# A change to a kernel

A Trainium2 kernel in raw Bass. Each change is traced through the code before it is run; then its result is given, and at the end why.

## The inputs

From the reference program:

~~~python
kernel_name = 'mk_gnn_resnorm_d1_gnn_r8_d41a4d'
_drawn_inputs = setup_inputs
def setup_inputs(seed: int=0):
    np.random.seed(seed)
    _w = jnp.asarray
    def _rec_inputs():
        import jax
        import jax.numpy as jnp
        _gk = jax.random.key(seed)
        x = -0.0001978 + 0.9998 * jax.random.normal(jax.random.fold_in(_gk, 1), (12500, 64), jnp.float32)
        _s = jax.random.randint(jax.random.fold_in(_gk, 2), (100000,), 0, 12500, jnp.int32)
        _d = jax.random.randint(jax.random.fold_in(_gk, 3), (100000,), 0, 12500, jnp.int32)
        _loop = jnp.arange(12500, dtype=jnp.int32)
        src = jnp.concatenate([_s, _d, _loop])
        dst = jnp.concatenate([_d, _s, _loop])
        _o = jnp.argsort(dst, stable=True)
        src = src[_o]
        dst = dst[_o]
        edge_attr_64 = 5.93493e-05 + 1.00006 * jax.random.normal(jax.random.fold_in(_gk, 11), (212500, 64), jnp.float32)
        return (x, src, dst, edge_attr_64)
    x, src, dst, edge_attr_64 = _rec_inputs()
    def _L0_gnn_setup():
        import jax, jax.numpy as jnp
        import numpy as np
        N = 12500
        E = 150000
        D = 64
        def leaky_relu(x, slope=0.2):
            return jnp.where(x >= 0, x, slope * x)
        key = jax.random.key(seed)
        ks = jax.random.split(key, 10)
        indices = jax.random.randint(ks[0], (2, E), 0, N, dtype=jnp.int64)
        features = jax.random.normal(ks[1], (N, D), dtype=jnp.float32)
        e_r = jax.random.normal(ks[2], (E, D), dtype=jnp.float32)
        s = 1.0 / np.sqrt(D)
        W1_w = jax.random.normal(ks[3], (D, D), dtype=jnp.float32) * s
        W1_b = jax.random.normal(ks[4], (D,), dtype=jnp.float32) * s
        W2_w = jax.random.normal(ks[5], (D, D), dtype=jnp.float32) * s
        W2_b = jax.random.normal(ks[6], (D,), dtype=jnp.float32) * s
        Watt_w = jax.random.normal(ks[7], (D, D), dtype=jnp.float32) * s
        Watt_b = jax.random.normal(ks[8], (D,), dtype=jnp.float32) * s
        return {'indices': indices, 'features': features, 'e_r': e_r, 'num_nodes': N, 'W1_w': W1_w, 'W1_b': W1_b, 'W2_w': W2_w, 'W2_b': W2_b, 'Watt_w': Watt_w, 'Watt_b': Watt_b}
    _L0_gnn_all = _L0_gnn_setup()
    _L0_gnn_in = {k: v for k, v in _L0_gnn_all.items() if k in ('W1_w', 'W1_b', 'W2_w', 'W2_b', 'Watt_w', 'Watt_b')}
    del _L0_gnn_all
    return {'x': x, 'src': src, 'dst': dst, 'edge_attr_64': edge_attr_64, 'L0_gnn_W1_w': _L0_gnn_in['W1_w'], 'L0_gnn_W1_b': _L0_gnn_in['W1_b'], 'L0_gnn_W2_w': _L0_gnn_in['W2_w'], 'L0_gnn_W2_b': _L0_gnn_in['W2_b'], 'L0_gnn_Watt_w': _L0_gnn_in['Watt_w'], 'L0_gnn_Watt_b': _L0_gnn_in['Watt_b']}
def setup_inputs(seed=0):
    import zlib
    import numpy as np
    out = dict(_drawn_inputs(seed))
    spreads = {}
    factors = {'L0_gnn_Watt_b': 4.767}
    for name, (base, spread) in spreads.items():
        noise = np.random.default_rng([zlib.crc32(name.encode()), seed]).standard_normal(out[name].shape)
        drawn = base * np.exp(spread * noise) if base else spread * noise
        out[name] = jnp.asarray(drawn.astype(out[name].dtype))
    for name, factor in factors.items():
        out[name] = (out[name] * factor).astype(out[name].dtype)
    return out
~~~

## The kernel

This version passes the check below. Parts that the changes do not touch are left out, as marked.

~~~python
from collections import namedtuple
from contextlib import ExitStack
import concourse.bass as bass
from concourse import mybir
ALU = mybir.AluOpType
ACT = mybir.ActivationFunctionType
AX = mybir.AxisListType
F32 = mybir.dt.float32
BF16 = mybir.dt.bfloat16
I32 = mybir.dt.int32
P = 128
MAIN = 17
TAIL = 2
TILES = MAIN + TAIL
CHUNK = 4
BUFS = 4
SEARCH_ROW = 1700
STEP = 8
PIECES = 4
MASKED = float(2 ** 100)
FAR = MASKED
LOWEST = -3.0e38
SLOPE = 0.2
EPS_ALPHA = 1e-9
EPS_NORM = 1e-5
Block = namedtuple("Block", "n four two fours twos known")
def at_block(turn, k):
    return Block(turn * BUFS + k, k % BUFS, k % 2, turn + k // BUFS, turn * 2 + k // 2, isinstance(turn, int))
def gnn_layer(nc, x, src, dst, edge_attr, w1, b1, w2, b2, watt, batt, out):
    N, D = x.shape
    E, = src.shape
    BLOCKS = (N + P - 1) // P
    LAST = BLOCKS - 1
    LAST_NODES = N - LAST * P
    WINDOW = TILES * P
    ROWS = E // SEARCH_ROW
    CHUNKS = [range(a, min(a + CHUNK, TILES)) for a in range(0, TILES, CHUNK)]
    NC = len(CHUNKS)
    PIECE_CHUNKS = [range(a, min(a + 2, NC)) for a in range(0, NC, 2)]
    NP = len(PIECE_CHUNKS)
    ROW = (2 + TAIL) * P
    SUMS = 3 * (D + 1)
    STEPS = [range(a, min(a + STEP, BLOCKS)) for a in range(0, BLOCKS, STEP)]
    ROW_STEP, FIRST_STEP, WINDOW_STEP = 0, 11, 12
    LAG = 13
    PIECE = STEP * (len(STEPS) // PIECES)
    TURNS = (BLOCKS - 2) // BUFS
    EARLY = LAST - 4
    DEVIATED = [(0, EARLY), (EARLY, LAST), (LAST, BLOCKS)]
    POOLED = [(0, EARLY // 2), (EARLY // 2, EARLY)]
    NORMED = [(EARLY, LAST), (LAST, BLOCKS)]
    SCALE = D ** -0.5
    LANES = ROWS
    STATE = D + 2
# ... lines 55 to 58 left out
    with ExitStack() as ctx:
        def sb(name, shape, dt=F32):
            return ctx.enter_context(nc.sbuf_tensor(name, shape, dt))
        def bank(name, dt=F32):
            return ctx.enter_context(nc.psum_tensor(name, [P, 512 * 4 // mybir.dt.size(dt)], dt))
        def sem(name):
            return ctx.enter_context(nc.semaphore(name))
        def by_chunk(name):
            return [sem(f"{name}_{c}") for c in range(NC)]
        def by_piece(name):
            return [sem(f"{name}_{p}") for p in range(NP)]
        table = nc.dram_tensor("table", (N, 2 * D), F32, kind="Internal").ap()
        state = nc.dram_tensor("state", (BLOCKS * P + P, STATE), F32, kind="Internal").ap()
# ... lines 72 to 108 left out
        start_row = sb("start_row", [1, P])
        count_row = sb("count_row", [1, P])
        start_i = sb("start_i", [1, P], I32)
        count_i = sb("count_i", [1, P], I32)
        src_i = [sb(f"src_i{k}", [P, TILES], I32) for k in range(BUFS)]
        dst_i = [sb(f"dst_i{k}", [P, TILES], I32) for k in range(BUFS)]
        edge = [sb(f"edge{k}", [P, TILES, D]) for k in range(2)]
        got = [sb(f"got{k}", [P, TILES, 2 * D + 1]) for k in range(BUFS)]
        row_i = [sb(f"row_i{k}", [1, ROW], I32) for k in range(2)]
        hot = [sb(f"hot{k}", [P, TILES, P], BF16) for k in range(BUFS)]
        hotT = [sb(f"hotT{k}", [P, TILES, P], BF16) for k in range(2)]
        raw = [sb(f"raw{k}", [P, TILES]) for k in range(2)]
        base = sb("base", [P, 1])
# ... lines 122 to 161 left out
        def part(width, dt=F32):
            taken[0] += width
            return spare[0:LANES, 2 * (taken[0] - width):2 * taken[0]].bitcast(dt)
# ... lines 165 to 183 left out
        consts = sem("consts")
# ... lines 185 to 187 left out
        x_set = sem("x_set")
# ... lines 189 to 209 left out
        h_sb = sem("h_sb")
        part_done = [sem(f"part_done{k}") for k in range(3)]
        rest_done = [sem(f"rest_done{k}") for k in range(2)]
        table_out = sem("table_out")
        h3_ready = sem("h3_ready")
        index_in = [sem(f"index_in{k}") for k in range(BUFS)]
        edge_in = [sem(f"edge_in{k}") for k in range(2)]
        gathered = [[sem(f"gathered{k}_{c}") for c in range(NC)] for k in range(BUFS)]
        row_in = [sem(f"row_in{k}") for k in range(2)]
        hot_built = by_chunk("hot_built")
        hot_ps = by_piece("hot_ps")
        hot_sb = by_piece("hot_sb")
        hd_ready = by_piece("hd_ready")
        added = by_chunk("added")
        tanh_done = by_chunk("tanh_done")
        scored = by_chunk("scored")
# ... lines 226 to 233 left out
        weighted = by_piece("weighted")
# ... lines 235 to 265 left out
        def pipeline(e, step):
            def turn(t, k):
                step(*(at_block(t, k + j) for j in (-3, -2, -1, 0, 1, 2)))
            for k in range(-1, BUFS):
                turn(0, k)
            with e.Fori(1, TURNS) as t:
                for k in range(BUFS):
                    turn(t, k)
            for k in range(TURNS * BUFS, BLOCKS + 3):
                turn(0, k)
        def exists(b):
            return not b.known or 0 <= b.n < BLOCKS
        def follows(b, n):
            return not b.known or b.n >= n
        def cols(c):
            return CHUNKS[c][0], CHUNKS[c][-1] + 1
        def piece(p):
            return CHUNKS[PIECE_CHUNKS[p][0]][0], CHUNKS[PIECE_CHUNKS[p][-1]][-1] + 1
        def expanded(g):
            k = g % (2 * CHUNK)
            return ps_hd[g // (2 * CHUNK)][:, k * D:(k + 1) * D]
        def node_rows(t, b, a, z):
            if b.known:
                return t[:, b.n, a:z]
            return t[:, bass.ds(b.n, 1), a:z].rearrange("p a d -> p (a d)")
        def h_rest(s, part):
            n = len(STEPS[s])
            return hrest[part][s % 2][:, 0:n * D].rearrange("p (b d) -> p b d", d=D)
        def normalise(e, a, z, centred, normed, count):
            y = hx[:, a:z, 0:D]
            e.tensor_tensor(y, y, stats[:, a:z, 0:1].to_broadcast([P, z - a, D]), ALU.subtract).then_inc(centred, 1)
            e.wait_ge(centred, count)
            e.tensor_tensor(y, y, rstd[:, a:z].rearrange("p (b a) -> p b a", a=1).to_broadcast([P, z - a, D]),
                            ALU.mult).then_inc(normed, 1)
        def is_general(e):
            e.wait_ge(windows_ready, 1)
            return e.value_load(general_i[0:1, 0:1], min_val=0, max_val=2 * E) > 0
        def piece_blocks(e, body):
            for k in range(PIECES):
                a, z = k * PIECE, (k + 1) * PIECE if k < PIECES - 1 else BLOCKS
                with e.Fori(0, z - a) as i:
                    body(Block(i + a, 0, 0, 0, 0, False), k, i)
        @block.sync
        def _(sp):
            def load_x(k):
                a, z = k * PIECE, (k + 1) * PIECE if k < PIECES - 1 else LAST
                sp.dma_start(x_piece[k][:, 0:z - a, :], x[a * P:z * P, :].rearrange("(b p) d -> p b d", p=P))\
                    .then_inc(x_in[k], 16)
            load_x(0)
            sp.wait_ge(consts, 2)
            for k in range(2):
                sp.dma_start(watt2[k * D:(k + 1) * D, k * D:(k + 1) * D], watt).then_inc(watt_in, 16)
# ... lines 318 to 320 left out
            sp.dma_start(next_first[0:ROWS - 1, :], dst.rearrange("(r c) -> r c", r=ROWS)[1:ROWS, 0:1],
                         allow_slow_non_contiguous=True).then_inc(next_in, 16)
            for k in range(1, PIECES):
                load_x(k)
            sp.dma_start(x_piece[PIECES - 1][0:LAST_NODES, LAST - (PIECES - 1) * PIECE, :], x[LAST * P:N, :]).then_inc(x_in[PIECES - 1], 16)
            sp.dma_start(w12[:, 0, :], w1).then_inc(w12_in, 16)
            sp.dma_start(w12[:, 1, :], w2).then_inc(w12_in, 16)
# ... lines 328 to 330 left out
            for s, blocks in enumerate(STEPS):
                sp.wait_ge(x_set, min(s // (PIECE // STEP), PIECES - 1) + 1)
                sp.wait_ge(h_sb, s + 1)
                a, z = blocks[0], min(blocks[-1] + 1, LAST)
                sp.dma_start(table[a * P:z * P, :].rearrange("(b p) d -> p b d", p=P), hx[:, a:z, :])\
                    .then_inc(table_out, 16)
            sp.dma_start(table[LAST * P:N, :], hx[0:LAST_NODES, LAST, :]).then_inc(table_out, 16)
            def first_edge(b):
                return sp.value_load(start_i[0:1, b.n:b.n + 1] if b.known else start_i[0:1, bass.ds(b.n, 1)],
                                     min_val=0, max_val=E - WINDOW)
            def load_indices(b, o):
                for tile, vector in ((src_i[b.four], src), (dst_i[b.four], dst)):
                    sp.dma_start(tile[:, 0:MAIN], vector[bass.ds(o, MAIN * P)].rearrange("(p g) -> p g", g=MAIN))\
                        .then_inc(index_in[b.four], 16)
                    sp.dma_start(tile[:, MAIN:TILES],
                                 vector[bass.ds(o + MAIN * P, TAIL * P)].rearrange("(g p) -> p g", p=P),
                                 allow_slow_non_contiguous=True).then_inc(index_in[b.four], 16)
            def load_edges(b, o):
                sp.dma_start(edge[b.two][:, 0:MAIN, :],
                             edge_attr[bass.ds(o, MAIN * P), :].rearrange("(p g) d -> p g d", g=MAIN))\
                    .then_inc(edge_in[b.two], 16)
                sp.dma_start(edge[b.two][:, MAIN:TILES, :],
                             edge_attr[bass.ds(o + MAIN * P, TAIL * P), :].rearrange("(g p) d -> p g d", p=P))\
                    .then_inc(edge_in[b.two], 16)
            def load_row(b, o):
                ends = dst[bass.ds(o, MAIN * P)].rearrange("(a p g) -> a p g", a=1, g=MAIN)[:, :, 0:MAIN:MAIN - 1]
                sp.dma_start(row_i[b.two][:, 0:2 * P].rearrange("a (p e) -> a p e", e=2), ends,
                             allow_slow_non_contiguous=True).then_inc(row_in[b.two], 16)
                sp.dma_start(row_i[b.two][:, 2 * P:ROW],
                             dst[bass.ds(o + MAIN * P, TAIL * P)].rearrange("(a n) -> a n", a=1))\
                    .then_inc(row_in[b.two], 16)
            def step(third, before, prev, b, nxt, ahead):
                if not exists(b):
                    return
                edges_at = first_edge(b)
                indices_at = first_edge(ahead) if exists(ahead) else None
                if follows(b, 2):
                    sp.wait_ge(scored[NC - 1], b.n - 1)
                    sp.wait_ge(ids_set, b.n - 1)
                load_edges(b, edges_at)
                load_row(b, edges_at)
                if exists(ahead):
                    load_indices(ahead, indices_at)
            def general_tile(t):
                sp.wait_ge(g_put, (t + 1) * 16)
                sp.dma_start(g_edge, edge_attr.rearrange("(p c) d -> p c d", p=LANES)[:, bass.ds(t, 1), :]
                             .rearrange("p c d -> p (c d)")).then_inc(g_in[0], 16)
                for k, tile, vector in ((1, g_src, src), (2, g_dst, dst)):
                    sp.dma_start(tile, vector.rearrange("(p c) -> p c", p=LANES)[:, bass.ds(t, 1)],
                                 allow_slow_non_contiguous=True).then_inc(g_in[k], 16)
            with sp.If(is_general(sp)):
                with sp.Fori(0, E // LANES) as t:
                    general_tile(t)
                sp.wait_ge(g_put, (E // LANES + 1) * 16)
                for k in range(PIECES):
                    a, z = k * PIECE, (k + 1) * PIECE if k < PIECES - 1 else BLOCKS
                    sp.dma_start(state_piece[k][:, 0:z - a, :],
                                 state[a * P:z * P, :].rearrange("(b p) d -> p b d", p=P)).then_inc(g_back, 16)
            with sp.Else():
                for n in range(2):
                    load_indices(at_block(0, n), first_edge(at_block(0, n)))
                pipeline(sp, step)
            def store(a, z):
                sp.dma_start(out[a * P:z * P, :].rearrange("(b p) d -> p b d", p=P), hx[:, a:z, 0:D])\
                    .then_inc(stored, 16)
            for k, (a, z) in enumerate(POOLED):
                sp.wait_ge(pool_normed, k + 1)
                store(a, z)
# ... lines 399 to 404 left out
        def _(pool):
            pool.memset(watt2[:, :], 0.0).then_inc(consts, 1)
            pool.memset(x_piece[PIECES - 1][:, LAST - (PIECES - 1) * PIECE, :], 0.0).then_inc(consts, 1)
            pool.iota(bound_row_i[:, :], pattern=[[P, P]], base=0, channel_multiplier=0).then_inc(consts, 1)
            pool.iota(bound_i[:, :], pattern=[[0, 1]], base=0, channel_multiplier=P).then_inc(consts, 1)
            pool.memset(ident[:, :], 0.0).then_inc(consts, 1)
            pool.wait_ge(consts, 5)
            pool.affine_select(out=ident[:, :], in_=ident[:, :], compare_op=ALU.not_equal, fill=1.0,
                               base=0, pattern=[[-1, P]], channel_multiplier=1).then_inc(consts, 1)
            pool.iota(iota_i[:, :], pattern=[[1, P]], base=0, channel_multiplier=0).then_inc(consts, 1)
            for k in range(BUFS):
                pool.memset(got[k][:, MAIN:TILES, 0:2 * D], 0.0).then_inc(consts, 1)
            def place_x(k):
                pool.wait_ge(x_in[k], 16 if k < PIECES - 1 else 32)
                a, z = k * PIECE, (k + 1) * PIECE if k < PIECES - 1 else BLOCKS
                pool.tensor_copy(hx[:, a:z, D:2 * D], x_piece[k][:, 0:z - a, :]).then_inc(x_set, 1)
            place_x(0)
            pool.wait_ge(row_ready, 1)
            pool.indirect_dma_start(rows_i[0:BLOCKS + 1, :], None, dst.rearrange("(r c) -> r c", r=ROWS),
                                    bass.IndirectOffsetOnAxis(ap=row_idx[0:BLOCKS + 1, :], axis=0),
                                    bounds_check=ROWS - 1, oob_is_err=True).then_inc(rows_got, 16)
            for k in range(1, PIECES):
                place_x(k)
            pool.wait_ge(x_set, PIECES)
            pool.wait_ge(consts, 11)
            pool.wait_ge(table_out, 16 * (len(STEPS) + 1))
            pool.wait_ge(xT_ps, len(STEPS))
            def gather(third, before, prev, b, nxt, ahead):
                if not exists(b):
                    return
                if follows(b, BUFS):
                    pool.wait_ge(weighted[0], b.n - (BUFS - 1))
                pool.wait_ge(index_in[b.four], (b.fours + 1) * 64)
                n = pool.value_load(count_i[0:1, b.n:b.n + 1] if b.known else count_i[0:1, bass.ds(b.n, 1)],
                                    min_val=0, max_val=E)
                for c, tiles in enumerate(CHUNKS):
                    if c in (2, 4) and follows(b, BUFS):
                        pool.wait_ge(consts, 11)
                        pool.wait_ge(weighted[c // 2], b.n - (BUFS - 1))
                    for g in tiles:
                        def rows():
                            pool.indirect_dma_start(got[b.four][:, g, 0:2 * D], None, table,
                                                    bass.IndirectOffsetOnAxis(ap=src_i[b.four][:, g:g + 1], axis=0),
                                                    bounds_check=N - 1, oob_is_err=True)\
                                .then_inc(gathered[b.four][c], 16)
                        if g < MAIN:
                            rows()
                        else:
                            with pool.If(n > g * P):
                                rows()
                            with pool.Else():
                                pool.inc_swdge_sem([gathered[b.four][c]], [16], mode="add")
            def general_tile(t):
                def rows(k, tile, source, index):
                    pool.indirect_dma_start(tile, None, source, bass.IndirectOffsetOnAxis(ap=index, axis=0),
                                            bounds_check=source.shape[0] - 1, oob_is_err=True).then_inc(g_got[k], 16)
                loads, tiles = pool.to_reg((t + 1) * 16), pool.to_reg(t + 1)
                pool.wait_ge(consts, 11)
                pool.wait_ge(g_in[1], loads)
                pool.wait_ge(g_in[2], loads)
                rows(0, g_source, table, g_src)
                rows(1, g_target, table, g_dst)
                rows(2, g_old, state, g_dst)
                pool.wait_ge(consts, 11)
                pool.wait_ge(g_new_done, tiles)
                pool.indirect_dma_start(state, bass.IndirectOffsetOnAxis(ap=g_to, axis=0), g_new, None,
                                        bounds_check=state.shape[0] - 1, oob_is_err=True).then_inc(g_put, 16)
            with pool.If(is_general(pool)):
                pool.memset(g_lower, 1.0).then_inc(g_lower_set, 1)
# ... lines 474 to 478 left out
                pool.dma_start(state.rearrange("(p c) d -> p c d", p=P),
                               state_piece[0][:, 0:1, :].to_broadcast([P, BLOCKS + 1, STATE])).then_inc(g_put, 16)
                pool.wait_ge(g_put, 16)
                with pool.Fori(0, E // LANES) as t:
# ... lines 483 to 489 left out
        def _(act):
            act.wait_ge(w_ps, 1)
            act.activation(watt2T[:, :], ps_misc[:, 0:P], ACT.Copy).then_inc(w_sb, 1)
            def copy_xT(s):
                n = len(STEPS[s]) * D
                act.wait_ge(xT_ps, s + 1)
                if s >= 2:
                    act.wait_ge(h_ps, s - 1)
                act.activation(xT[s % 2][:, 0:n], ps_hd[s % 2][:, 0:n], ACT.Copy).then_inc(xT_sb, 1)
            def split_h(s, part):
                a, z = STEPS[s][0], STEPS[s][-1] + 1
                if part == 0:
                    act.wait_ge(h_sb, s + 1)
                    h, scale = hx[:, a:z, 0:D], SCALE
                else:
                    act.wait_ge(rest_done[part - 1], s + 1)
                    h, scale = h_rest(s, part - 1), 1.0
                act.activation(h3[:, a:z, part, :], h, ACT.Copy, scale=scale).then_inc(part_done[part], 1)
# ... lines 508 to 518 left out
            def copy_hot(b, p):
                a, z = piece(p)
                act.wait_ge(hot_ps[p], b.n + 1)
                if follows(b, 2):
                    act.wait_ge(hd_ready[p], b.n - 1)
                ps = ps_hot[(b.two + p) % 2][:, 0:(z - a) * P].rearrange("p (g e) -> p g e", e=P)
                act.activation(hotT[b.two][:, a:z, :], ps, ACT.Copy).then_inc(hot_sb[p], 1)
            def tanh(b, c):
                a, z = cols(c)
                act.wait_ge(added[c], b.n + 1)
                act.activation(edge[b.two][:, a:z, :], edge[b.two][:, a:z, :], ACT.Tanh).then_inc(tanh_done[c], 1)
            def set_ids(b):
                act.wait_ge(index_in[b.four], (b.fours + 1) * 64)
                if follows(b, 1):
                    act.wait_ge(arg_done, b.n)
                ids = dst_i[b.four][:, 0:MAIN]
                act.activation(here[:, :], ids, ACT.Copy, scale=FAR)
                act.activation(away[:, :], ids, ACT.Copy, scale=-FAR).then_inc(here_set, 1)
                act.wait_ge(here_set, b.n + 1)
                act.activation(from_first[:, :], ids, ACT.Identity, bias=here[:, 0:1], scale=-FAR)
                act.activation(from_last[:, :], ids, ACT.Identity, bias=away[:, MAIN - 1:MAIN], scale=FAR)
                act.wait_ge(row_in[b.two], (b.twos + 1) * 32)
                act.activation(row_here[:, :], row_i[b.two][:, :], ACT.Copy, scale=FAR).then_inc(ids_set, 1)
            def weigh(b):
                act.wait_ge(arg_done, b.n + 1)
                act.activation(weight[:, :], arg[:, :], ACT.Exp).then_inc(weights_done, 1)
            def split(b, k, p):
                a, z = piece(p)
                if k == 0:
                    act.wait_ge(weighted[p], b.n + 1)
                    if p == 0 and follows(b, 1):
                        act.wait_ge(summed, b.n)
# ... lines 551 to 553 left out
            def copy_sum_prod(b):
                act.wait_ge(spT_ps, b.n + 1)
                act.activation(sum_prodT[:, :], m_spT, ACT.Copy).then_inc(spT_sb, 1)
            def deviations(k):
                a, z = DEVIATED[k]
                act.wait_ge(y_done, z)
                act.activation(std[:, a:z], stats[:, a:z, 1], ACT.Sqrt, bias=eps_col[:, 0:1]).then_inc(std_ready, 1)
            def step(third, before, prev, b, nxt, ahead):
                if exists(b):
                    tanh(b, 0)
                    tanh(b, 1)
                if exists(nxt):
                    copy_hot(nxt, 0)
                if exists(prev):
                    weigh(prev)
                if exists(b):
                    tanh(b, 2)
                if exists(nxt):
                    copy_hot(nxt, 1)
                    copy_hot(nxt, 2)
                if exists(prev):
                    for p in range(NP):
                        split(prev, 0, p)
                if exists(b):
                    tanh(b, 3)
                if exists(prev):
                    for p in range(NP):
                        split(prev, 1, p)
                if exists(b):
                    tanh(b, 4)
                    set_ids(b)
                if exists(before):
                    copy_sum_prod(before)
                if b.known and b.n == LAST:
                    deviations(0)
            def general_tile(t):
                act.wait_ge(g_added, t + 1)
                act.activation(g_edge, g_edge, ACT.Tanh).then_inc(g_tanh_done, 1)
                act.wait_ge(g_args, t + 1)
                act.activation(g_prob, g_arg, ACT.Exp)
                act.activation(g_keep, g_fade, ACT.Exp).then_inc(g_exps, 1)
# ... lines 595 to 605 left out
        def _(pe):
            pe.wait_ge(consts, 6)
            pe.wait_ge(watt_in, 32)
            pe.transpose(ps_misc[:, 0:P], watt2[:, :], ident[:, :]).then_inc(w_ps, 1)
            def transpose_x(s):
                if s % (PIECE // STEP) == 0 and s // (PIECE // STEP) < PIECES:
                    k = s // (PIECE // STEP)
                    pe.wait_ge(x_in[k], 16 if k < PIECES - 1 else 32)
                if s >= 2:
                    pe.wait_ge(xT_sb, s - 1)
# ... lines 616 to 622 left out
            def project(s):
                pe.wait_ge(xT_sb, s + 1)
                if s >= 2:
                    pe.wait_ge(h_sb, s - 1)
                for k in range(0, len(STEPS[s]), 2):
                    last = pe.matmul(ps_sc[s % 2][:, k * D:(k + 2) * D], xT[s % 2][:, k * D:(k + 2) * D],
                                     watt2T[:, :], start=True, stop=True)
                last.then_inc(h_ps, 1)
# ... lines 631 to 702 left out
            def transpose_sum_prod(b):
                pe.wait_ge(sp_done, b.n + 1)
                pe.transpose(m_spT, sum_prod[:, :], ident[:, :]).then_inc(spT_ps, 1)
            def dense(b):
                pe.wait_ge(spT_sb, b.n + 1)
                pe.matmul(a_out, sum_prodT[:, :], w12T[:, :], start=True, stop=True).then_inc(out_ps, 1)
# ... lines 709 to 711 left out
            def step(third, before, prev, b, nxt, ahead):
                if exists(third):
                    dense(third)
                if exists(b):
                    expand(b, 0)
                if exists(prev):
                    lay_rows(prev)
                if exists(b):
                    expand(b, 1)
                    expand(b, 2)
                if exists(prev):
                    lay_back(prev)
                if exists(before):
                    for p in range(NP):
                        sum_edges(before, p)
                if exists(nxt):
                    for p in range(NP):
                        transpose_hot(nxt, p)
                if exists(before):
                    transpose_sum_prod(before)
            def general_tile(t):
                pe.wait_ge(g_wide, t + 1)
                pe.transpose(ps_hd[0][0:LANES, 0:LANES], g_dst_wide, ident[0:LANES, 0:LANES])
                pe.transpose(ps_hd[1][0:LANES, 0:LANES], g_score_wide, ident[0:LANES, 0:LANES])\
                    .then_inc(g_wide_ps, 1)
                pe.wait_ge(g_sent_done, t + 1)
                pe.matmul(ps_sc[0][0:LANES, 0:D + 1], g_same, g_sent, start=True, stop=True).then_inc(g_sums_ps, 1)
            def general_block(b, k, i):
                pe.matmul(a_sum[:, 0:D + 1], ident[:, :], state_piece[k][:, bass.ds(i, 1), 0:D + 1].rearrange("p a d -> p (a d)"),
                          start=True, stop=True).then_inc(summed, 1)
                transpose_sum_prod(b)
                dense(b)
                pe.wait_ge(own["z1"], b.n + 1)
# ... lines 745 to 752 left out
        def _(dve):
            done = [0]
            def link(ins):
                done[0] += 1
                ins.then_inc(dve_c, 1)
                dve.wait_ge(dve_c, done[0])
# ... lines 759 to 781 left out
            BOUNDS = BLOCKS + 1
            def pick_rows():
                dve.wait_ge(row_ps, 1)
                link(dve.tensor_scalar(row_f[0:BOUNDS, :], ps_acc[0:BOUNDS, 0:1], float(ROWS - 1), None, ALU.min))
                dve.tensor_copy(row_idx[0:BOUNDS, :], row_f[0:BOUNDS, :]).then_inc(row_ready, 1)
            def find_first():
                dve.wait_ge(rows_got, 16)
                link(dve.tensor_scalar(below[0:BOUNDS, :], rows_i[0:BOUNDS, :], bound[0:BOUNDS, 0:1], None,
                                       ALU.is_lt))
                link(dve.tensor_reduce(below_n[0:BOUNDS, :], below[0:BOUNDS, :], AX.X, ALU.add))
                dve.scalar_tensor_tensor(out=first[0:BOUNDS, :], in0=row_f[0:BOUNDS, :], scalar=float(SEARCH_ROW),
                                         in1=below_n[0:BOUNDS, :], op0=ALU.mult, op1=ALU.add)\
                    .then_inc(first_ready, 1)
# ... lines 795 to 805 left out
            def step_h(s):
                a, z = STEPS[s][0], STEPS[s][-1] + 1
                dve.wait_ge(h_ps, s + 1)
                dve.tensor_tensor(hx[:, a:z, 0:D], ps_sc[s % 2][:, 0:(z - a) * D].rearrange("p (b d) -> p b d", d=D),
                                  batt_bc[:, :].rearrange("p (a d) -> p a d", a=1).to_broadcast([P, z - a, D]),
                                  ALU.add).then_inc(h_sb, 1)
# ... lines 812 to 841 left out
            dve.wait_ge(h3_ready, 1)
            dve.wait_ge(x_set, PIECES)
            dve.wait_ge(xT_ps, len(STEPS))
            for k in range(BUFS):
                dve.memset(got[k][:, :, 2 * D:2 * D + 1], 1.0).then_inc(ones_set, 1)
            dve.memset(gap[:, :], 0.0).then_inc(gap_set, 1)
            dve.memset(row_gap[:, :], 0.0).then_inc(gap_set, 1)
            dve.wait_ge(ones_set, BUFS)
            dve.wait_ge(gap_set, 2)
            def chain(name, ins, b):
                ins.then_inc(own[name], 1)
                dve.wait_ge(own[name], b.n + 1)
            def place(b):
                dve.wait_ge(index_in[b.four], (b.fours + 1) * 64)
                if follows(b, 1):
                    dve.wait_ge(hot_built[NC - 1], b.n)
                chain("rel", dve.tensor_scalar(
                    dst_rel[:, :, :], dst_i[b.four][:, :].rearrange("p (g a) -> p g a", a=1).to_broadcast([P, TILES, 2]),
                    base[:, 0:1], None, ALU.subtract), b)
                chain("base", dve.tensor_scalar(base[:, :], base[:, :], float(P), None, ALU.add), b)
            def build_hot(b, c):
                a, z = cols(c)
                if c == 0 and follows(b, BUFS):
                    dve.wait_ge(summed, b.n - (BUFS - 1))
                dve.tensor_tensor(
                    hot[b.four][:, a:z, :].rearrange("p g (n a) -> p g n a", a=2),
                    iota_h[:, :].rearrange("p (z n a) -> p z n a", z=1, a=2).to_broadcast([P, z - a, P // 2, 2]),
                    dst_rel[:, a:z, :].rearrange("p g (z a) -> p g z a", z=1).to_broadcast([P, z - a, P // 2, 2]),
                    ALU.is_equal).then_inc(hot_built[c], 1)
            def add(b, c):
                a, z = cols(c)
                if c == 0:
                    dve.wait_ge(edge_in[b.two], (b.twos + 1) * 32)
                dve.wait_ge(gathered[b.four][c], (b.fours + 1) * (16 * (z - a)))
                dve.tensor_tensor(edge[b.two][:, a:z, :], edge[b.two][:, a:z, :], got[b.four][:, a:z, 0:D],
                                  ALU.add).then_inc(added[c], 1)
            def dot(b, c):
                a, z = cols(c)
                dve.wait_ge(consts, 11)
                dve.wait_ge(tanh_done[c], b.n + 1)
                dve.wait_ge(hd_ready[c // 2], b.n + 1)
                for k, g in enumerate(CHUNKS[c]):
                    last = dve.tensor_tensor_reduce(
                        out=edge[b.two][:, g, :], in0=edge[b.two][:, g, :],
                        in1=expanded(g), scale=1.0, scalar=0.0,
                        op0=ALU.mult, op1=ALU.add, accum_out=raw[b.two][:, g:g + 1])
                last.then_inc(scored[c], 1)
            def finish_scores(b):
                dve.wait_ge(scored[NC - 1], b.n + 1)
                chain("score", dve.scalar_tensor_tensor(out=score[:, :], in0=raw[b.two][:, :], scalar=SLOPE,
                                                        in1=raw[b.two][:, :], op0=ALU.mult, op1=ALU.max), b)
                chain("fwd", dve.tensor_tensor_scan(run_max[:, :], gap[:, 0:MAIN], score[:, 0:MAIN], LOWEST,
                                                    ALU.add, ALU.max), b)
                ends = MAIN - 1
                dve.tensor_tensor_scan(part_max[:, ends::-1], gap[:, MAIN:0:-1], run_max[:, ends::-1], LOWEST,
                                       ALU.add, ALU.max).then_inc(runs_done, 1)
            def scan_row(b):
                dve.wait_ge(rows_ps, b.n + 1)
                chain("row", dve.tensor_tensor_scan(row_max[:, :], row_gap[:, 0:ROW], ps_row[0:1, 0:ROW], LOWEST,
                                                    ALU.add, ALU.max), b)
                dve.tensor_tensor_scan(row_max[:, ROW - 1::-1], row_gap[:, ROW:0:-1], row_max[:, ROW - 1::-1], LOWEST,
                                       ALU.add, ALU.max).then_inc(row_done, 1)
            def exponents(b):
                dve.wait_ge(back_ps, b.n + 1)
                chain("first", dve.scalar_tensor_tensor(out=first_max[:, :], in0=from_first[:, :], scalar=m_back[:, 0:1],
                                                        in1=part_max[:, :], op0=ALU.add, op1=ALU.max), b)
                chain("last", dve.scalar_tensor_tensor(out=edge_max[:, :], in0=from_last[:, :], scalar=m_back[:, 1:2],
                                                       in1=first_max[:, :], op0=ALU.add, op1=ALU.max), b)
                dve.tensor_tensor(arg[:, MAIN:TILES], score[:, MAIN:TILES], m_back[:, 2:2 + TAIL], ALU.subtract)
                dve.tensor_tensor(arg[:, 0:MAIN], score[:, 0:MAIN], edge_max[:, :], ALU.subtract).then_inc(arg_done, 1)
            def set_gaps(b):
                dve.wait_ge(ids_set, b.n + 1)
                dve.wait_ge(arg_done, b.n)
                dve.tensor_tensor(gap[:, 1:MAIN], here[:, 0:MAIN - 1], here[:, 1:MAIN], ALU.subtract)
                chain("gap", dve.tensor_tensor(row_gap[:, 1:ROW], row_here[:, 0:ROW - 1], row_here[:, 1:ROW],
                                               ALU.subtract), b)
            def weight_rows(b, p):
                a, z = piece(p)
                if p == 0:
                    dve.wait_ge(weights_done, b.n + 1)
                dve.tensor_tensor(rows[:, a:z, :], got[b.four][:, a:z, D:2 * D + 1],
                                  weight[:, a:z].rearrange("p (g d) -> p g d", d=1).to_broadcast([P, z - a, D + 1]),
                                  ALU.mult).then_inc(weighted[p], 1)
            def rest(b, k, p):
                a, z = piece(p)
                dve.wait_ge(part_set[k][p], b.n + 1)
                if k == 0:
                    dve.tensor_tensor(rows[:, a:z, :], rows[:, a:z, :], parts[:, a:z, 0, :], ALU.subtract)\
                        .then_inc(rest_set[p], 1)
                else:
                    dve.tensor_tensor(parts[:, a:z, 2, :], rows[:, a:z, :], parts[:, a:z, 1, :], ALU.subtract)\
                        .then_inc(parts_done[p], 1)
            def neighbours(b, split_sums=True):
                dve.wait_ge(summed, b.n + 1)
                if split_sums:
                    chain("sum", dve.tensor_reduce(sums[:, :], a_sum.rearrange("p (s d) -> p d s", s=3), AX.X, ALU.add), b)
                else:
                    chain("sum", dve.tensor_copy(sums[:, :], a_sum[:, 0:D + 1]), b)
                chain("den", dve.tensor_scalar(den[:, :], sums[:, D:D + 1], EPS_ALPHA, None, ALU.add), b)
                chain("rden", dve.reciprocal(rden[:, :], den[:, :]), b)
                dve.tensor_scalar(h_neigh[:, :], sums[:, 0:D], rden[:, 0:1], None, ALU.mult)\
                    .then_inc(h_neigh_done, 1)
                dve.wait_ge(h_neigh_done, b.n + 1)
                xb = node_rows(hx, b, D, 2 * D)
                dve.tensor_tensor(sum_prod[:, 0:D], h_neigh[:, :], xb, ALU.add)
                dve.tensor_tensor(sum_prod[:, D:2 * D], h_neigh[:, :], xb, ALU.mult).then_inc(sp_done, 1)
            def residual(b, part):
                if part == 0:
                    dve.wait_ge(out_ps, b.n + 1)
                    dve.tensor_tensor(z1[:, :], a_out, b12[:, :], ALU.add).then_inc(own["z1"], 1)
                    return
                dve.wait_ge(own["z1"], b.n + 1)
                chain("z2", dve.scalar_tensor_tensor(out=z2[:, :], in0=z1[:, :], scalar=SLOPE, in1=z1[:, :],
                                                     op0=ALU.mult, op1=ALU.max), b)
                chain("y", dve.tensor_tensor(y_new[:, :], node_rows(hx, b, D, 2 * D), z2[:, :], ALU.add), b)
                dve.bn_stats(bn6[:, :], y_new[:, :]).then_inc(own["bn"], 1)
                dve.tensor_copy(node_rows(hx, b, 0, D), y_new[:, :])
                dve.wait_ge(consts, 11)
                dve.wait_ge(own["bn"], b.n + 1)
                chain("aggr", dve.bn_aggr(mean_var[:, :], bn6[:, :]), b)
                dve.tensor_copy(node_rows(stats, b, 0, 2), mean_var[:, :]).then_inc(y_done, 1)
            def invert(k):
                a, z = DEVIATED[k]
                dve.wait_ge(std_ready, k + 1)
                dve.reciprocal(rstd[:, a:z], std[:, a:z]).then_inc(rstd_ready, 1)
            def normalise_part(k):
                invert(k + 1)
                dve.wait_ge(rstd_ready, k + 2)
                normalise(dve, *NORMED[k], centred, normed, k + 1)
            def step(third, before, prev, b, nxt, ahead):
                if exists(third):
                    residual(third, 0)
                if exists(prev):
                    finish_scores(prev)
                if exists(third):
                    residual(third, 1)
                if exists(b):
                    add(b, 0)
                if exists(nxt):
                    place(nxt)
                    build_hot(nxt, 0)
                    build_hot(nxt, 1)
                if exists(prev):
                    scan_row(prev)
                if exists(b):
                    add(b, 1)
                    dot(b, 0)
                if exists(nxt):
                    build_hot(nxt, 2)
                    build_hot(nxt, 3)
                    build_hot(nxt, 4)
                if exists(prev):
                    exponents(prev)
                if exists(b):
                    add(b, 2)
                    dot(b, 1)
                if exists(prev):
                    for p in range(NP):
                        weight_rows(prev, p)
                if exists(b):
                    add(b, 3)
                if exists(prev):
                    for p in range(NP):
                        rest(prev, 0, p)
                if exists(b):
                    dot(b, 2)
                    add(b, 4)
                if exists(before):
                    neighbours(before)
                if exists(b):
                    dot(b, 3)
                if exists(prev):
                    for p in range(NP):
                        rest(prev, 1, p)
                if exists(b):
                    dot(b, 4)
                    set_gaps(b)
            LINKS = 19
            def general_tile(t):
                links = [0]
                def own_next(ins):
                    links[0] += 1
                    ins.then_inc(g_own, 1)
                    dve.wait_ge(g_own, t * LINKS + links[0])
                dve.wait_ge(g_in[2], (t + 1) * 16)
                own_next(dve.tensor_copy(g_dst_f, g_dst))
                own_next(dve.tensor_copy(g_dst_wide, g_dst_f.to_broadcast([LANES, LANES])))
                dve.wait_ge(g_in[0], (t + 1) * 16)
                for k in range(3):
                    dve.wait_ge(g_got[k], (t + 1) * 16)
                dve.tensor_tensor(g_edge, g_edge, g_source[:, 0:D], ALU.add).then_inc(g_added, 1)
                dve.wait_ge(g_tanh_done, t + 1)
                own_next(dve.tensor_tensor(g_edge, g_edge, g_target[:, 0:D], ALU.mult))
                own_next(dve.tensor_reduce(g_raw, g_edge, AX.X, ALU.add))
                own_next(dve.tensor_scalar(g_scaled, g_raw, SCALE, None, ALU.mult))
                own_next(dve.scalar_tensor_tensor(out=g_score, in0=g_scaled, scalar=SLOPE, in1=g_scaled,
                                                  op0=ALU.mult, op1=ALU.max))
                dve.tensor_copy(g_score_wide, g_score.to_broadcast([LANES, LANES])).then_inc(g_wide, 1)
                dve.wait_ge(g_wide_ps, t + 1)
                own_next(dve.tensor_scalar(g_same, ps_hd[0][0:LANES, 0:LANES], g_dst_f, None, ALU.is_equal))
                own_next(dve.tensor_scalar(g_far, ps_hd[0][0:LANES, 0:LANES], g_dst_f, -MASKED,
                                           ALU.not_equal, ALU.mult))
                own_next(dve.tensor_tensor(g_far, g_far, ps_hd[1][0:LANES, 0:LANES], ALU.add))
                own_next(dve.tensor_reduce(g_most, g_far, AX.X, ALU.max))
                own_next(dve.tensor_tensor(g_new[:, D + 1:D + 2], g_most, g_old[:, D + 1:D + 2], ALU.max))
                own_next(dve.tensor_tensor(g_arg, g_score, g_new[:, D + 1:D + 2], ALU.subtract))
                dve.tensor_tensor(g_fade, g_old[:, D + 1:D + 2], g_new[:, D + 1:D + 2], ALU.subtract)\
                    .then_inc(g_args, 1)
                own_next(dve.tensor_tensor(g_before, g_same, g_lower, ALU.mult))
                own_next(dve.tensor_reduce(g_earlier, g_before, AX.X, ALU.max))
                own_next(dve.tensor_tensor(g_rise, g_slot, g_dst_f, ALU.subtract))
                own_next(dve.tensor_tensor(g_move, g_rise, g_earlier, ALU.mult))
                own_next(dve.tensor_tensor(g_scaled, g_dst_f, g_move, ALU.add))
                own_next(dve.tensor_copy(g_to, g_scaled))
                dve.wait_ge(g_exps, t + 1)
                dve.tensor_copy(g_sent[:, D:D + 1], g_prob)
                dve.tensor_scalar(g_sent[:, 0:D], g_source[:, D:2 * D], g_prob, None, ALU.mult)\
                    .then_inc(g_sent_done, 1)
                own_next(dve.tensor_scalar(g_new[:, 0:D + 1], g_old[:, 0:D + 1], g_keep, None, ALU.mult))
                dve.wait_ge(g_sums_ps, t + 1)
                dve.tensor_tensor(g_new[:, 0:D + 1], g_new[:, 0:D + 1], ps_sc[0][0:LANES, 0:D + 1], ALU.add)\
                    .then_inc(g_new_done, 1)
                assert links[0] == LINKS, links
            def general_block(b, k, i):
                neighbours(b, False)
                residual(b, 0)
                residual(b, 1)
# ... lines 1069 to 1084 left out
_INS = ['x', 'src', 'dst', 'edge_attr_64', 'L0_gnn_W1_w', 'L0_gnn_W1_b', 'L0_gnn_W2_w', 'L0_gnn_W2_b',
        'L0_gnn_Watt_w', 'L0_gnn_Watt_b']
def kernel(**inputs):
# ... lines 1088 to 1092 left out
    for name in _INS:
        a = _np.ascontiguousarray(inputs[name])
        arrays[f"in_{name}"] = a
        args.append(nc.dram_tensor(f"in_{name}", a.shape, mybir.dt.from_np(a.dtype), kind="ExternalInput").ap())
    args.append(nc.dram_tensor("out_0", arrays["in_x"].shape, F32, kind="ExternalOutput").ap())
# ... lines 1098 to 1101 left out
~~~

## The check

Each version is built for the chip and then run in the instruction-level simulator with its race detector on. The run must end, and the outputs must be finite and agree with the reference within bounds. A version can fail by a data race, a semaphore race, a deadlock, NaN or inf, wrong values, a read of memory that it has not written, or a refusal by the build. The simulator fills memory that was never written with NaN and refuses most reads of bytes that still belong to an earlier tile. The race detector takes semaphore waits and drains, with what follows from them, as order. Queue order serves between TensorE's matmuls and transposes, except in the row-tile case below; on another engine it does not order a compute instruction's write after an earlier compute instruction's read, whatever the distance. It also counts as data races, when nothing orders them, two engines on one PSUM bank and 32-partition quadrant, reads included; two matmuls from different row tiles of one tiling mode into one bank and quadrant; and two Pool instructions in which different Q7 cores both read or both write the same 16 partitions, the cores being counted from each operand's start partition. A wait on an engine's compute instruction covers its earlier compute instructions. Most reads of SBUF or PSUM bytes last written under another tensor's name are refused, padding included.

## Change 1, to the kernel above

~~~diff
--- before.py
+++ after.py
@@ -112,6 +112,7 @@
         count_i = sb("count_i", [1, P], I32)
         src_i = [sb(f"src_i{k}", [P, TILES], I32) for k in range(BUFS)]
         dst_i = [sb(f"dst_i{k}", [P, TILES], I32) for k in range(BUFS)]
+        zeros = sb("zeros", [P, D])
         edge = [sb(f"edge{k}", [P, TILES, D]) for k in range(2)]
         got = [sb(f"got{k}", [P, TILES, 2 * D + 1]) for k in range(BUFS)]
         row_i = [sb(f"row_i{k}", [1, ROW], I32) for k in range(2)]
@@ -213,7 +214,8 @@
         table_out = sem("table_out")
         h3_ready = sem("h3_ready")
         index_in = [sem(f"index_in{k}") for k in range(BUFS)]
-        edge_in = [sem(f"edge_in{k}") for k in range(2)]
+        zeros_set = sem("zeros_set")
+        laid = [sem(f"laid{k}") for k in range(BUFS)]
         gathered = [[sem(f"gathered{k}_{c}") for c in range(NC)] for k in range(BUFS)]
         row_in = [sem(f"row_in{k}") for k in range(2)]
         hot_built = by_chunk("hot_built")
@@ -345,13 +347,16 @@
                     sp.dma_start(tile[:, MAIN:TILES],
                                  vector[bass.ds(o + MAIN * P, TAIL * P)].rearrange("(g p) -> p g", p=P),
                                  allow_slow_non_contiguous=True).then_inc(index_in[b.four], 16)
-            def load_edges(b, o):
-                sp.dma_start(edge[b.two][:, 0:MAIN, :],
+            def lay_edges(b, o):
+                sp.dma_start(got[b.four][:, 0:MAIN, 0:D],
                              edge_attr[bass.ds(o, MAIN * P), :].rearrange("(p g) d -> p g d", g=MAIN))\
-                    .then_inc(edge_in[b.two], 16)
-                sp.dma_start(edge[b.two][:, MAIN:TILES, :],
+                    .then_inc(laid[b.four], 16)
+                sp.dma_start(got[b.four][:, MAIN:TILES, 0:D],
                              edge_attr[bass.ds(o + MAIN * P, TAIL * P), :].rearrange("(g p) d -> p g d", p=P))\
-                    .then_inc(edge_in[b.two], 16)
+                    .then_inc(laid[b.four], 16)
+                sp.dma_start(got[b.four][:, :, D:2 * D],
+                             zeros[:, :].rearrange("p (g d) -> p g d", g=1).to_broadcast([P, TILES, D]))\
+                    .then_inc(laid[b.four], 16)
             def load_row(b, o):
                 ends = dst[bass.ds(o, MAIN * P)].rearrange("(a p g) -> a p g", a=1, g=MAIN)[:, :, 0:MAIN:MAIN - 1]
                 sp.dma_start(row_i[b.two][:, 0:2 * P].rearrange("a (p e) -> a p e", e=2), ends,
@@ -362,15 +367,17 @@
             def step(third, before, prev, b, nxt, ahead):
                 if not exists(b):
                     return
-                edges_at = first_edge(b)
-                indices_at = first_edge(ahead) if exists(ahead) else None
                 if follows(b, 2):
-                    sp.wait_ge(scored[NC - 1], b.n - 1)
+                    sp.wait_ge(zeros_set, 1)
+                    for p in range(NP):
+                        sp.wait_ge(weighted[p], b.n - 1)
                     sp.wait_ge(ids_set, b.n - 1)
-                load_edges(b, edges_at)
-                load_row(b, edges_at)
+                row_at = first_edge(b)
+                ahead_at = first_edge(ahead) if exists(ahead) else None
+                load_row(b, row_at)
                 if exists(ahead):
-                    load_indices(ahead, indices_at)
+                    load_indices(ahead, ahead_at)
+                    lay_edges(ahead, ahead_at)
             def general_tile(t):
                 sp.wait_ge(g_put, (t + 1) * 16)
                 sp.dma_start(g_edge, edge_attr.rearrange("(p c) d -> p c d", p=LANES)[:, bass.ds(t, 1), :]
@@ -387,8 +394,11 @@
                     sp.dma_start(state_piece[k][:, 0:z - a, :],
                                  state[a * P:z * P, :].rearrange("(b p) d -> p b d", p=P)).then_inc(g_back, 16)
             with sp.Else():
+                sp.wait_ge(x_set, PIECES)
+                sp.wait_ge(zeros_set, 1)
                 for n in range(2):
                     load_indices(at_block(0, n), first_edge(at_block(0, n)))
+                    lay_edges(at_block(0, n), first_edge(at_block(0, n)))
                 pipeline(sp, step)
             def store(a, z):
                 sp.dma_start(out[a * P:z * P, :].rearrange("(b p) d -> p b d", p=P), hx[:, a:z, 0:D])\
@@ -414,6 +424,7 @@
             pool.iota(iota_i[:, :], pattern=[[1, P]], base=0, channel_multiplier=0).then_inc(consts, 1)
             for k in range(BUFS):
                 pool.memset(got[k][:, MAIN:TILES, 0:2 * D], 0.0).then_inc(consts, 1)
+            pool.memset(zeros[:, :], 0.0).then_inc(zeros_set, 1)
             def place_x(k):
                 pool.wait_ge(x_in[k], 16 if k < PIECES - 1 else 32)
                 a, z = k * PIECE, (k + 1) * PIECE if k < PIECES - 1 else BLOCKS
@@ -432,21 +443,16 @@
             def gather(third, before, prev, b, nxt, ahead):
                 if not exists(b):
                     return
-                if follows(b, BUFS):
-                    pool.wait_ge(weighted[0], b.n - (BUFS - 1))
+                pool.wait_ge(laid[b.four], (b.fours + 1) * 48)
                 pool.wait_ge(index_in[b.four], (b.fours + 1) * 64)
                 n = pool.value_load(count_i[0:1, b.n:b.n + 1] if b.known else count_i[0:1, bass.ds(b.n, 1)],
                                     min_val=0, max_val=E)
                 for c, tiles in enumerate(CHUNKS):
-                    if c in (2, 4) and follows(b, BUFS):
-                        pool.wait_ge(consts, 11)
-                        pool.wait_ge(weighted[c // 2], b.n - (BUFS - 1))
                     for g in tiles:
                         def rows():
                             pool.indirect_dma_start(got[b.four][:, g, 0:2 * D], None, table,
                                                     bass.IndirectOffsetOnAxis(ap=src_i[b.four][:, g:g + 1], axis=0),
-                                                    bounds_check=N - 1, oob_is_err=True)\
-                                .then_inc(gathered[b.four][c], 16)
+                                                    compute_op=ALU.add).then_inc(gathered[b.four][c], 16)
                         if g < MAIN:
                             rows()
                         else:
@@ -525,8 +531,10 @@
                 act.activation(hotT[b.two][:, a:z, :], ps, ACT.Copy).then_inc(hot_sb[p], 1)
             def tanh(b, c):
                 a, z = cols(c)
-                act.wait_ge(added[c], b.n + 1)
-                act.activation(edge[b.two][:, a:z, :], edge[b.two][:, a:z, :], ACT.Tanh).then_inc(tanh_done[c], 1)
+                act.wait_ge(gathered[b.four][c], (b.fours + 1) * (16 * (z - a)))
+                if follows(b, 2):
+                    act.wait_ge(scored[c], b.n - 1)
+                act.activation(edge[b.two][:, a:z, :], got[b.four][:, a:z, 0:D], ACT.Tanh).then_inc(tanh_done[c], 1)
             def set_ids(b):
                 act.wait_ge(index_in[b.four], (b.fours + 1) * 64)
                 if follows(b, 1):
@@ -868,13 +876,6 @@
                     iota_h[:, :].rearrange("p (z n a) -> p z n a", z=1, a=2).to_broadcast([P, z - a, P // 2, 2]),
                     dst_rel[:, a:z, :].rearrange("p g (z a) -> p g z a", z=1).to_broadcast([P, z - a, P // 2, 2]),
                     ALU.is_equal).then_inc(hot_built[c], 1)
-            def add(b, c):
-                a, z = cols(c)
-                if c == 0:
-                    dve.wait_ge(edge_in[b.two], (b.twos + 1) * 32)
-                dve.wait_ge(gathered[b.four][c], (b.fours + 1) * (16 * (z - a)))
-                dve.tensor_tensor(edge[b.two][:, a:z, :], edge[b.two][:, a:z, :], got[b.four][:, a:z, 0:D],
-                                  ALU.add).then_inc(added[c], 1)
             def dot(b, c):
                 a, z = cols(c)
                 dve.wait_ge(consts, 11)
@@ -975,8 +976,6 @@
                     finish_scores(prev)
                 if exists(third):
                     residual(third, 1)
-                if exists(b):
-                    add(b, 0)
                 if exists(nxt):
                     place(nxt)
                     build_hot(nxt, 0)
@@ -984,7 +983,6 @@
                 if exists(prev):
                     scan_row(prev)
                 if exists(b):
-                    add(b, 1)
                     dot(b, 0)
                 if exists(nxt):
                     build_hot(nxt, 2)
@@ -993,19 +991,15 @@
                 if exists(prev):
                     exponents(prev)
                 if exists(b):
-                    add(b, 2)
                     dot(b, 1)
                 if exists(prev):
                     for p in range(NP):
                         weight_rows(prev, p)
-                if exists(b):
-                    add(b, 3)
                 if exists(prev):
                     for p in range(NP):
                         rest(prev, 0, p)
                 if exists(b):
                     dot(b, 2)
-                    add(b, 4)
                 if exists(before):
                     neighbours(before)
                 if exists(b):
~~~

### Trace

**Step 1. The hunks in order.**
- 1: new SBUF tile `zeros` [P, 64], 256 bytes per partition.
- 2: `edge_in` (2) goes; `zeros_set` (1) and `laid` (4) come.
- 3: `load_edges` becomes `lay_edges`: edges into `got[b.four][:, :, 0:D]`, zeros into `D:2*D`, three increments of 16 on `laid`.
- 4: SP `step`: `scored` wait replaced by `zeros_set` and all `weighted[p]`; value loads moved below the waits; `lay_edges` two blocks ahead.
- 5: SP `Else`: waits on `x_set` and `zeros_set`; blocks 0 and 1 laid early.
- 6: Pool memset of `zeros`.
- 7: Pool `gather`: waits on `laid`; `weighted` and two `consts` waits go; the gather gets `compute_op=ALU.add` and loses its `bounds_check` and `oob_is_err` arguments.
- 8: ACT `tanh` reads `got`, writes `edge`, waits on `gathered` and `scored`.
- 9 to 14: DVE `add` and its five calls go.

**Step 2. Do the sums come out the same?** A table row is `hx[:, a:z, :]`, with h in 0:64 and x in 64:128. After the lay, `got` holds edge | 0. The adding gather gives edge + h | x, so `tanh` sees the old operand and `weight_rows` reads x from `D:2*D+1`, column 128 being the ones memset. Edge layouts `(p g)` for MAIN and `(g p)` for TAIL equal those of `load_indices`, so edges and sources still line up. A skipped tail tile has edge | 0 and its `gathered` count from `inc_swdge_sem`; it is finite and initialised, where previously it held zeros or an older block's rows. Values agree.

**Step 3. Is the accumulate legal and isolated?** The Trainium skill's DMA page ties accumulation to SWDGE issued from GpSimd, which this is, with F32 on both sides. The same page warns that any other write to an accumulating DMA's destination must be separated by a completion semaphore. Each gather g touches only `got[:, g, 0:2*D]`; destinations differ between gathers. The lay is separated by `pool.wait_ge(laid[b.four], (b.fours + 1) * 48)`: three DMAs of 16 each, so block 0 needs 48, block 4 needs 96, and block 97 (slot 1, fours 24) needs 1200 after 25 uses of slot 1. Only the full total is waited for, as that page requires of DMAs sharing a count. Keyword acceptance by the builder cannot be seen in the printed lines; source indices are drawn below 12500, so dropping the `bounds_check` argument changes no address.

**Step 4. Can the lay overwrite a block still being read?** SP at b lays b+2 in slot (b+2)%4, last held by b-2. With `weighted[p] >= b.n - 1` for p = 0, 1, 2, block b-2 has finished all its `weight_rows`. At b=2: block 4 into slot 0 after block 0's counts are 1. Middle, b=50: block 52 into slot 0 after block 48 (count 49). Last lay, b=95: block 97 into slot 1 after block 93.
What about ACT's new read of `got[:, a:z, 0:D]`? `weight_rows` waits `weights_done`, from `weigh` behind `arg_done`, behind `finish_scores` and `scored[NC - 1]`; every `dot(b, c)` waited `tanh_done[c]`. All five tanh reads are thus before `weighted`. Ordered.

**Step 5. Do the removed Pool waits leave the gather unguarded?** The gather for b used to wait on `weighted` of b-4. It now waits for `laid`, whose DMAs SP issued after `weighted` of b-4 in all pieces. The order passes through SP. The next use of `gathered[b.four]` or `laid[b.four]` cannot come before ACT's or Pool's earlier wait, because that chain runs through tanh and the scores, so no foreign increment can satisfy a wait.

**Step 6. First use of `got`.** Pool memsets `got[k][:, MAIN:TILES, 0:2*D]` at the start, before `place_x`. SP waits `x_set >= PIECES`, a Pool increment after those memsets, so the lay follows them. Where `x_piece` lives is left out; the wait on `xT_ps` before gathers suggests it may share `got`. If so, its readers are `place_x` (covered by `x_set`) and the transposes. SP never waits `xT_ps`, but its table loop waits `h_sb` up to 13; `step_h` waits `h_ps`, `project` waits `xT_sb`, and `copy_xT` waits `xT_ps`. That covers the transposes of all 13 steps. Other setup tenants are guarded before the old gathers by waits that SP has too (`windows_ready` through `is_general`). DVE's ones land in column 128, which the lay does not touch.

**Step 7. `zeros` and the broadcast.** `pool.memset(zeros[:, :], 0.0)` raises `zeros_set`, and SP waits it before the first lay. The source view [P, 1, 64] broadcast to [P, 19, 64] repeats only a source, which a DMA may do; the destination names each element once, with dim 0 on partitions. Growth of 256 bytes is small, and the total cannot be formed from the print.

**Step 8. Is `edge` safe with ACT as its writer?** `tanh(b, c)` overwrites columns read and rewritten by `dot(b-2, c)`; `scored[c] >= b.n - 1` means that block b-2's chunk c is done, the increment being on the chunk's last dot. Blocks 0 and 1 use fresh slots; if setup data shared `edge`, `gathered` follows `laid`, hence SP's `h_sb` and `windows_ready`, the waits that the old loads had.

**Step 9. Waits that went with `add`.** DVE reading `got` in `weight_rows(b)` is after `dot(b, 0..4)`, each behind a `tanh_done[c]` that follows `gathered`. `edge_in` has no remaining printed waiter. SP's `scored` wait also guarded `src_i` and DVE's reads of `dst_i`: `weighted` of b-2 follows its gathers and `place`, and `ids_set >= b.n - 1` still covers ACT's reads of `dst_i` and `row_i`. Same-engine reuse on DVE of `dst_rel`, `arg`, `score` and `raw` rests on `hot_built`, `weights_done`, `scored` and `own`, all kept.

**Step 10. Can it lock?** SP at b waits `weighted` of b-2, produced in DVE step b-1. That step needs indices of block b (`place(nxt)`), loaded in SP step b-2, and edges of b-1, laid in SP step b-3 or before the pipeline. For b=2: DVE step 1 needs block 2's indices, loaded in SP step 0 without a wait, and block 0's row, loaded in the same step. ACT step b-1 reaches `weigh(b-2)` after `tanh(b-1, 0)`, `tanh(b-1, 1)` and `copy_hot(b, 0)`, needing nothing from SP step b. At the end, b=96 and 97 have no `ahead`. No cycle.

**Step 11. Weighing.** No fault was found. The riskiest access is the accumulating gather over bytes that SP has just laid; `pool.wait_ge(laid[b.four], (b.fours + 1) * 48)` closes it, with the three `weighted[p]` waits closing slot reuse. The remaining doubts are the builder's acceptance of the accumulating gather and the unseen aliases. The forecast is a pass.

Verdict before the run: it passes the check (chance of passing: 82 in 100).

### Result

The version passed the check. It also gave the right result on a Trainium2 chip.

## Why change 1 passed

A near version read memory that it had not written, or went out of bounds:

~~~text
RuntimeError: Attempt to read data for sbuf tensor got0 (id: 57) accessed memory that's partially uninitialized
~~~

From that version to this one (the hunks that bear on the fault; 9 others are left out):

~~~diff
--- before.py
+++ after.py
@@ -346,11 +348,14 @@
                                  vector[bass.ds(o + MAIN * P, TAIL * P)].rearrange("(g p) -> p g", p=P),
                                  allow_slow_non_contiguous=True).then_inc(index_in[b.four], 16)
-            def load_edges(b, o):
-                sp.dma_start(edge[b.two][:, 0:MAIN, :],
+            def lay_edges(b, o):
+                sp.dma_start(got[b.four][:, 0:MAIN, 0:D],
                              edge_attr[bass.ds(o, MAIN * P), :].rearrange("(p g) d -> p g d", g=MAIN))\
-                    .then_inc(edge_in[b.two], 16)
-                sp.dma_start(edge[b.two][:, MAIN:TILES, :],
+                    .then_inc(laid[b.four], 16)
+                sp.dma_start(got[b.four][:, MAIN:TILES, 0:D],
                              edge_attr[bass.ds(o + MAIN * P, TAIL * P), :].rearrange("(g p) d -> p g d", p=P))\
-                    .then_inc(edge_in[b.two], 16)
+                    .then_inc(laid[b.four], 16)
+                sp.dma_start(got[b.four][:, :, D:2 * D],
+                             zeros[:, :].rearrange("p (g d) -> p g d", g=1).to_broadcast([P, TILES, D]))\
+                    .then_inc(laid[b.four], 16)
             def load_row(b, o):
                 ends = dst[bass.ds(o, MAIN * P)].rearrange("(a p g) -> a p g", a=1, g=MAIN)[:, :, 0:MAIN:MAIN - 1]
@@ -363,13 +368,15 @@
                 if not exists(b):
                     return
-                edges_at = first_edge(b)
-                indices_at = first_edge(ahead) if exists(ahead) else None
                 if follows(b, 2):
-                    sp.wait_ge(scored[NC - 1], b.n - 1)
+                    sp.wait_ge(zeros_set, 1)
+                    for p in range(NP):
+                        sp.wait_ge(weighted[p], b.n - 1)
                     sp.wait_ge(ids_set, b.n - 1)
-                load_edges(b, edges_at)
-                load_row(b, edges_at)
+                row_at = first_edge(b)
+                ahead_at = first_edge(ahead) if exists(ahead) else None
+                load_row(b, row_at)
                 if exists(ahead):
-                    load_indices(ahead, indices_at)
+                    load_indices(ahead, ahead_at)
+                    lay_edges(ahead, ahead_at)
             def general_tile(t):
                 sp.wait_ge(g_put, (t + 1) * 16)
@@ -388,6 +395,9 @@
                                  state[a * P:z * P, :].rearrange("(b p) d -> p b d", p=P)).then_inc(g_back, 16)
             with sp.Else():
+                sp.wait_ge(x_set, PIECES)
+                sp.wait_ge(zeros_set, 1)
                 for n in range(2):
                     load_indices(at_block(0, n), first_edge(at_block(0, n)))
+                    lay_edges(at_block(0, n), first_edge(at_block(0, n)))
                 pipeline(sp, step)
             def store(a, z):
@@ -433,19 +444,14 @@
                 if not exists(b):
                     return
-                if follows(b, BUFS):
-                    pool.wait_ge(weighted[0], b.n - (BUFS - 1))
+                pool.wait_ge(laid[b.four], (b.fours + 1) * 48)
                 pool.wait_ge(index_in[b.four], (b.fours + 1) * 64)
                 n = pool.value_load(count_i[0:1, b.n:b.n + 1] if b.known else count_i[0:1, bass.ds(b.n, 1)],
                                     min_val=0, max_val=E)
                 for c, tiles in enumerate(CHUNKS):
-                    if c in (2, 4) and follows(b, BUFS):
-                        pool.wait_ge(consts, 11)
-                        pool.wait_ge(weighted[c // 2], b.n - (BUFS - 1))
                     for g in tiles:
                         def rows():
                             pool.indirect_dma_start(got[b.four][:, g, 0:2 * D], None, table,
                                                     bass.IndirectOffsetOnAxis(ap=src_i[b.four][:, g:g + 1], axis=0),
- compute_op=ALU.add)\
-                                .then_inc(gathered[b.four][c], 16)
+                                                    compute_op=ALU.add).then_inc(gathered[b.four][c], 16)
                         if g < MAIN:
                             rows()
~~~

The weakest place is the adding gather, `compute_op=ALU.add` into `got[b.four][:, g, 0:2 * D]`. An accumulating DMA reads its destination, as the Trainium skill's DMA page says, so the bytes must be written and complete first. The printed Pool memset fills only `got[k][:, MAIN:TILES, 0:2 * D]`, and DVE's ones fill only the last column; for tiles 0 to 16, columns 0 to 127, no printed line of the near version writes to `got` by that name before the gather; whether `x_piece` lies in those bytes is not printed.

That version already had `compute_op=ALU.add` but no `lay_edges`, and its run stopped with "sbuf tensor got0 ... partially uninitialized". The message names no instruction; the first printed reads of `got0` under that name are block 0's adding gathers, and `add` and `weight_rows` read it only after them.

Here `lay_edges` puts edges in 0:D and zeros in D:2*D of all 19 tiles, and `pool.wait_ge(laid[b.four], (b.fours + 1) * 48)` holds the gather until all three DMAs have landed. Slot reuse is kept by SP's `sp.wait_ge(weighted[p], b.n - 1)`: block b+2's lay follows block b-2's last reader, so stale sums cannot enter either. The rule comes from the skill page, and the simulator's refusal of unwritten reads from the message. The chip also gave the right result.

The trace in hindsight. Step 1 miscounts: the diff has 12 hunks, so `add` and its five calls go in hunks 9 to 12, not 9 to 14; nothing rests on that count. Steps 3 and 4 decided it: the lay precedes the accumulate through 3 × 16 = 48 on `laid`, and slot reuse goes through `weighted`. The counts recompute: 98 blocks, block 97 in slot 1 as its 25th use, 25 × 48 = 1200; 13 setup steps. Step 2 covers the bytes that the near version lacked. Step 6 guessed that `x_piece` may share `got`; those lines are left out. Step 10 leans on partly unseen PE lines. The result settles that the builder accepts the accumulating gather without a `bounds_check` argument, and that no unseen alias broke this run.

To carry over. When a gather becomes an accumulating one, check that every destination byte is written for every slot and tile before it, and that the gather waits for the full count of those writes, which in turn wait for the slot's last readers.
